# A change to a kernel

A Trainium2 kernel in raw Bass. Each change is traced through the code before it is run; then its result is given, and at the end why.

## The inputs

From the reference program:

~~~python
kernel_name = 'mk_early_fusion_embed_d1_tok_img512_r4_80a040'
~~~

The reference program's inputs, by name, type and shape:

~~~text
x: float32 [4, 128, 50, 3]
x_txt: int32 [4, 512]
L0_tok_W0: float32 [3, 64]
L0_tok_as0: float32 [4, 16]
L0_tok_ad0: float32 [4, 16]
L0_tok_bg0: float32 [64]
L0_tok_R0: float32 [3, 64]
L0_tok_g0: float32 [64]
L0_tok_b0: float32 [64]
L0_tok_W1: float32 [64, 128]
L0_tok_as1: float32 [4, 32]
L0_tok_ad1: float32 [4, 32]
L0_tok_bg1: float32 [128]
L0_tok_R1: float32 [64, 128]
L0_tok_g1: float32 [128]
L0_tok_b1: float32 [128]
L0_tok_W2: float32 [128, 64]
L0_tok_as2: float32 [4, 16]
L0_tok_ad2: float32 [4, 16]
L0_tok_bg2: float32 [64]
L0_tok_R2: float32 [128, 64]
L0_tok_g2: float32 [64]
L0_tok_b2: float32 [64]
L0_tok_fpW: float32 [3200, 128]
L0_tok_fpb: float32 [128]
L0_tok_fng: float32 [128]
L0_tok_fnb: float32 [128]
L0_tok_edge_index: int32 [2, 148]
L0_txt_conv_w: float32 [128, 8000, 3]
L0_attn_in_proj_w: float32 [4, 128, 512]
L0_attn_conv_w: float32 [4, 256, 1, 4]
L0_attn_conv_b: float32 [4, 256]
L0_attn_x_proj_w: float32 [4, 256, 128]
L0_attn_dt_w: float32 [4, 256, 256]
L0_attn_dt_b: float32 [4, 256]
L0_attn_A_log: float32 [4, 256, 64]
L0_attn_D_param: float32 [4, 256]
L0_attn_out_w: float32 [4, 256, 128]
L0_attn_ln_g: float32 [4, 128]
L0_attn_ln_b: float32 [4, 128]
L0_ffn_pos_w: float32 [128, 1, 3]
L0_ffn_pos_b: float32 [128]
L0_ffn_qkv_w: float32 [384, 128]
L0_ffn_qkv_b: float32 [384]
L0_ffn_wo_w: float32 [128, 128]
L0_ffn_wo_b: float32 [128]
~~~

## The kernel

This version passes the check below. Parts that the changes do not touch are left out, as marked.

~~~python
from contextlib import ExitStack
import numpy as np
import concourse.bass as bass
from concourse import mybir
F32 = mybir.dt.float32
BF16 = mybir.dt.bfloat16
I32 = mybir.dt.int32
ALU = mybir.AluOpType
ACT = mybir.ActivationFunctionType
AX = mybir.AxisListType
P = 128
EPS = 1e-5
B, S = 4, 640
TILES = S // P
def embed_stage(nc, T, shared):
    h_tok, x_tok, ident = shared["h_tok"], shared["x_tok"], shared["ident"]
    DM = h_tok.shape[2]
    J = T["xT"].shape[2]
    NE = T["edges"].shape[1]
    H = 4
    CIN = [T["W"][l].shape[0] for l in range(3)]
    COUT = [T["W"][l].shape[1] for l in range(3)]
# ... lines 23 to 28 left out
    RING = 4
    EDGES = 37
# ... lines 31 to 35 left out
    with ExitStack() as ctx:
        def sb(name, shape, dt=F32):
            return ctx.enter_context(nc.sbuf_tensor("g_" + name, shape, dt))
        def ps(name, shape):
            return ctx.enter_context(nc.psum_tensor("g_" + name, shape, F32))
        def sem(name):
            return ctx.enter_context(nc.semaphore("g_" + name))
        ids = sb("ids", [P, 3, NT], I32)
        after = sb("after", [P, NT, DM])
# ... lines 45 to 48 left out
        def at(home, first, *shape):
            size = int(np.prod(shape))
            names = "abc"[:len(shape)]
            part = home[:, first:first + size]
            if len(shape) == 1:
                return part
            return part.rearrange(f"p ({' '.join(names)}) -> p {' '.join(names)}", **dict(zip(names, shape)))
# ... lines 56 to 95 left out
        stats = sb("stats", [P, 2 * J, 6])
        mean = sb("mean", [P, 2 * J])
        rstd = sb("rstd", [P, 2 * J])
# ... lines 99 to 116 left out
        prod_ready, added = sem("prod_ready"), sem("added")
# ... lines 118 to 134 left out
        with nc.Block() as block:
            @block.sync
            def _(sp):
# ... lines 138 to 140 left out
                sp.wait_ge(cleared, 3)
                sp.dma_start(ids_v[:, 1], src).then_inc(ids_loaded, 16)
                sp.dma_start(ids_v[1:P, 0], src[0:P - 1]).then_inc(ids_loaded, 16)
                sp.dma_start(ids_v[0:1, 0, :, 1:JJ], src[P - 1:P, :, 0:JJ - 1]).then_inc(ids_loaded, 16)
                sp.dma_start(ids_v[0:P - 1, 2], src[1:P]).then_inc(ids_loaded, 16)
                sp.dma_start(ids_v[P - 1:P, 2, :, 0:JJ - 1], src[0:1, :, 1:JJ]).then_inc(ids_loaded, 16)
                loads = [(ei_row[:], T["edges"].unsqueeze(0).to_broadcast([P, 2, NE])),
                         (ei_col[:, 0, :], T["edgesT"][0:E1, :]), (ei_col[0:E2, 1, :], T["edgesT"][E1:NE, :])]
                for l in range(3):
                    n = COUT[l]
                    for k in range(2 if l == 1 else 1):
                        at = slice(64 * k, 64 * k + CIN[l])
# ... lines 153 to 162 left out
                for dst, s in loads:
                    sp.dma_start(dst, s).then_inc(loaded, 16)
                with sp.Fori(0, PB) as pb:
                    sp.wait_ge(nrm_ready, pb * (3 * NG) + 1)
                    apart(sp)
                    sp.dma_start(x0T, T["xT"][:, bass.ds(pb * 2, 2)]).then_inc(x_loaded, 16)
                    sp.wait_ge(added, pb * (3 * NE) + (2 * NE + RING))
                    apart(sp)
                    sp.dma_start(fpw, T["fpW"].rearrange("(g p) n -> p g n", p=P)).then_inc(fpw_loaded, 16)
            @block.gpsimd
            def _(pool):
                pool.memset(ids[:], 4 * VOCAB).then_inc(cleared, 1)
                pool.memset(x_tok[:], 0.0).then_inc(cleared, 1)
# ... lines 176 to 182 left out
                for k, dst in ((1, h_tok), (0, x_tok), (2, after)):
                    for n in range(NT):
                        at = n // (TILES - 1) * TILES + 1 + n % (TILES - 1) if k < 2 else n
# ... lines 186 to 191 left out
                with pool.Fori(0, PB) as pb:
                    for l in range(3):
# ... lines 194 to 196 left out
                        with pool.Fori(0, NE // EDGES) as i:
# ... lines 198 to 200 left out
                            for q in range(EDGES):
                                j = pool.snap(src[q], min_val=0, max_val=J - 1)
                                last = q - RING if q >= RING else (EDGES - 1 - q) // RING * RING + q - EDGES
                                pool.wait_ge(added, lp * NE + i * EDGES + last + 1 + RING)
                                C = COUT[l] // H
                                pool.tensor_tensor(
# ... lines 207 to 209 left out
                                    ALU.mult).then_inc(prod_ready, 1)
            @block.scalar
            def _(act):
                act.sem_inc(xT_ready, 1)
                act.wait_ge(loaded, (NLOAD - 1) * 16)
                with act.Fori(0, PB) as pb:
                    for l in range(4):
# ... lines 217 to 219 left out
                        for bb in range(2):
                            with act.Fori(0, NB) as i:
                                def stage(g):
# ... lines 223 to 228 left out
                                    else:
                                        act.wait_ge(tr_ready, (pb * 3 + (l - 1)) * NG + i * BLK + (bb * GR + g + 1) + 1)
                                        w = 2 * P if COUT[l - 1] == P else P
                                        act.activation(xTs[:, r, 0:w], TB[r][:, 0:w], ACT.Gelu,
                                                       scale=gcol[:, l - 1:l], bias=bcol[:, l - 1:l]).then_inc(xT_ready, 1)
# ... lines 234 to 253 left out
                        act.activation(Ef, Ef, ACT.Exp).then_inc(sm_act, 1)
                        act.wait_ge(st_dve, (pb * 3 + l) * N_ST + 5)
                        act.activation(rstd[:], rstd[:], ACT.Sqrt).then_inc(st_act, 1)
                act.wait_ge(end_dve, 3)
                act.activation(rs2[:, 0:B], mv2[:, 0:B, 1], ACT.Sqrt).then_inc(end_act, 1)
                act.wait_ge(end_dve, 12)
                act.activation(rs2[:], mv2[:, :, 1], ACT.Sqrt).then_inc(end_act, 1)
# ... lines 261 to 331 left out
            def _(v):
# ... lines 333 to 335 left out
                done = [0]
                def chain(ins):
                    ins.then_inc(setup, 1)
                    done[0] += 1
                    v.wait_ge(setup, done[0])
                v.wait_ge(ids_loaded, 5 * 16)
                v.tensor_scalar(ids[:, 1, :], ids[:, 1, :], float(VOCAB), None, ALU.add).then_inc(ids_ready, 1)
                v.tensor_scalar(ids[:, 2, :], ids[:, 2, :], float(2 * VOCAB), None, ALU.add).then_inc(ids_ready, 1)
# ... lines 344 to 355 left out
                chain(v.tensor_scalar(perm[0:E2, 1, :], key_r[0:E2], key_c[0:E2, 1:2], 0.0, ALU.is_lt, ALU.add,
                                      accum_out=rank[0:E2, 1:2]))
# ... lines 358 to 360 left out
                v.tensor_copy(colb[0:E2, 1], col[0:E2, 1, :].unsqueeze(2).to_broadcast([E2, 2, P])).then_inc(perm_ready, 1)
# ... lines 362 to 397 left out
                with v.Fori(0, PB) as pb:
                    for l in range(4):
# ... lines 400 to 440 left out
                        scan(F, resetf_f, Ef, ALU.add, ALU.max).then_inc(sm_dve, 1)
# ... lines 442 to 444 left out
                        scan(M, keepr_f, F, ALU.mult, ALU.add, -1).then_inc(sm_dve, 1)
# ... lines 446 to 448 left out
                        scan(F, keepf_f, Ef, ALU.mult, ALU.add).then_inc(sm_dve, 1)
# ... lines 450 to 452 left out
                        scan(M, keepr_f, F, ALU.mult, ALU.add, -1).then_inc(sm_dve, 1)
                        v.wait_ge(sm_dve, D0 + 8)
                        v.reciprocal(M[:], M[:]).then_inc(sm_dve, 1)
# ... lines 456 to 458 left out
                        with v.Fori(0, NE // EDGES) as i:
# ... lines 460 to 462 left out
                            for q in range(EDGES):
                                j = v.snap(dst[q], min_val=0, max_val=J - 1)
                                e = lp * NE + i * EDGES + q
                                v.wait_ge(prod_ready, e + 1)
                                v.wait_ge(added, e + RING)
                                to = av[:, :, bass.ds(j, 1), :].rearrange("p b o c -> p b (o c)")
                                v.tensor_tensor(to, to, prod[:, q % RING, :, 0:n], ALU.add).then_inc(added, 1)
# ... lines 470 to 481 left out
                        v.tensor_tensor(rstd[:], stats[:, :, 2], stats[:, :, 5], ALU.add).then_inc(st_dve, 1)
                        v.wait_ge(st_dve, Q + 1)
                        v.tensor_scalar(mean[:], mean[:], 0.5, None, ALU.mult)
                        v.tensor_tensor(dif[:], dif[:], dif[:], ALU.mult).then_inc(st_dve, 1)
                        v.wait_ge(st_dve, Q + 2)
                        v.tensor_scalar(rstd[:], rstd[:], 1.0 / n, EPS, ALU.mult, ALU.add).then_inc(st_dve, 1)
# ... lines 488 to 490 left out
                        v.tensor_tensor(rstd[:], rstd[:], dif[:], ALU.add).then_inc(st_dve, 1)
                        v.wait_ge(st_act, lp + 1)
                        v.reciprocal(rstd[:], rstd[:]).then_inc(st_dve, 1)
# ... lines 494 to 496 left out
                def link(ins):
                    ins.then_inc(end_dve, 1)
                    ends[0] += 1
                    v.wait_ge(end_dve, ends[0])
                v.wait_ge(hv_ready, B + 1)
                hB = h_tok[:].rearrange("p (b j) c -> p b j c", b=B)
                xB = x_tok[:].rearrange("p (b j) c -> p b j c", b=B)
                hp = hB[:, :, 0, :]
                for b in range(B):
                    ins = v.bn_stats(st2[:, b, :], hp[:, b, :])
                link(ins)
                for b in range(B):
                    ins = v.bn_aggr(mv2[:, b, :], st2[:, b, :])
                link(ins)
                link(v.tensor_scalar(mv2[:, 0:B, 1], mv2[:, 0:B, 1], EPS, None, ALU.add))
                v.wait_ge(end_act, 1)
                link(v.reciprocal(rs2[:, 0:B], rs2[:, 0:B]))
# ... lines 514 to 516 left out
                link(ins)
                link(v.tensor_tensor(hp, hp, fng[:].unsqueeze(1).to_broadcast([P, B, DM]), ALU.mult))
                link(v.tensor_tensor(hp, hp, fnb[:].unsqueeze(1).to_broadcast([P, B, DM]), ALU.add))
# ... lines 520 to 524 left out
                link(v.tensor_tensor(hw, xw, hw, ALU.add))
                link(v.tensor_tensor(hw, hw, aB, ALU.add))
                for t in range(B * TILES):
                    ins = v.bn_stats(st2[:, t, :], h_tok[:, t, :])
                link(ins)
                for t in range(B * TILES):
                    ins = v.bn_aggr(mv2[:, t, :], st2[:, t, :])
                link(ins)
                link(v.tensor_scalar(mv2[:, :, 1], mv2[:, :, 1], EPS, None, ALU.add))
                v.wait_ge(end_act, 2)
                link(v.reciprocal(rs2[:], rs2[:]))
                for t in range(B * TILES):
                    ins = v.tensor_scalar(x_tok[:, t, :], h_tok[:, t, :], mv2[:, t, 0:1], rs2[:, t:t + 1],
                                          ALU.subtract, ALU.mult)
                link(ins)
def mamba_stage(nc, T, shared):
    x_tok, ident = shared["x_tok"], shared["ident"]
    LAYERS, DM = T["in_w"].shape[0], T["in_w"].shape[1]
    DT = T["in_w"].shape[2] // 2 // P
    NST = T["A_log"].shape[2]
    W = DT * S
    KC = T["cwr"].shape[1]
# ... lines 547 to 562 stand in the diff
            return ctx.enter_context(nc.sbuf_tensor("m_" + name, shape, dt))
        def sem(name):
            return ctx.enter_context(nc.semaphore("m_" + name))
        inw = sb("inw", [P, LAYERS, 2 * DT * P])
        convw = sb("convw", [P, LAYERS, KC, DT * P])
        xw = sb("xw", [P, LAYERS, DT, 2 * NST])
        dtw = sb("dtw", [P, LAYERS, DT, DT * P])
        outw = sb("outw", [P, LAYERS, DT, DM])
        convb = sb("convb", [P, LAYERS, DT])
        dtb = sb("dtb", [P, LAYERS, DT])
        dvec = sb("dvec", [P, LAYERS, DT])
        A = sb("A", [P, LAYERS, DT, NST])
        gcol = sb("gcol", [P, LAYERS])
        bcol = sb("bcol", [P, LAYERS])
# ... lines 577 to 584 stand in the diff
        soft = sb("soft", [P, W])
        dt_ = sb("dt", [P, 2, DT, S])
# ... lines 587 to 623 stand in the diff
        def place(q):
            return q // B, q % B
        def pieces(a, b):
            out = []
            while a < b:
                e = min(b, (a // 512 + 1) * 512)
                out.append((a, e))
                a = e
            return out
        with nc.Block() as block:
            @block.sync
            def _(sp):
                for l in range(LAYERS):
                    for dst, src in (
                        (cwrow[:, l], T["cwr"][l:l + 1].to_broadcast([P, KC, DT * P])),
                        (inw[:, l], T["in_w"][l]),
                        (xw[:, l, :, 0:NST], T["xw"][l, :, NST:2 * NST].rearrange("(a k) n -> k a n", k=P)),
                        (xw[:, l, :, NST:], T["xw"][l, :, 0:NST].rearrange("(a k) n -> k a n", k=P)),
                        (dtw[:, l], T["dw"][l].rearrange("(a k) n -> k a n", k=P)),
                        (outw[:, l], T["ow"][l].rearrange("(a k) n -> k a n", k=P)),
                        (convb[:, l], T["cb"][l]),
                        (dtb[:, l], T["db"][l]),
                        (dvec[:, l], T["D"][l]),
                        (A[:, l], T["A_log"][l].rearrange("(a k) n -> k a n", k=P)),
                        (gcol[:, l:l + 1], T["ln_g"][l].unsqueeze(1)),
                        (bcol[:, l:l + 1], T["ln_b"][l].unsqueeze(1)),
                    ):
                        sp.dma_start(dst, src).then_inc(w_loaded[l], 16)
                sp.dma_start(grow[:], T["ln_g"][LAST:LAST + 1, :].to_broadcast([P, DM])).then_inc(w_loaded[LAST], 16)
# ... lines 653 to 660 stand in the diff
                    if n == 0:
                        sp.wait_ge(bc_stored, (p + 1) * 32)
                    if n == STORE and p + 1 < NLB:
# ... lines 664 to 675 stand in the diff
                                       inw[:, l, 0:DT * P].unsqueeze(1).to_broadcast([P, KC, DT * P]), ALU.mult
                                       ).then_inc(convw_ready, 1)
                pool.wait_ge(convw_ready, LAYERS)
                def w_unit(g):
                    p, n = at(g)
                    if n == 0:
                        pool.wait_ge(u_ready, p + 1)
                    pool.wait_ge(bc_loaded[g % UB], (g // UB + 1) * 16)
                    if g >= RH:
                        pool.wait_ge(prod_ready, g - RH + 1)
                        pool.wait_ge(tail_ready, g - RH + 1)
                    pool.tensor_tensor(hs[:, g % RH], u[:, p % 2], BC[:, g % UB:g % UB + 1, 0:S].to_broadcast([P, DT, S]),
                                       ALU.mult).then_inc(w_ready, 1)
                def tail_unit(g):
                    pool.wait_ge(scan_done, 2 * g + 2)
                    if g >= RP:
# ... lines 692 to 698 stand in the diff
                for g in range(UNITS):
                    if g + AHEAD < UNITS:
                        w_unit(g + AHEAD)
                    tail_unit(g)
            @block.scalar
            def _(act):
                for l in range(LAYERS):
# ... lines 706 to 712 stand in the diff
                    def one(d):
                        if n == 0 and d == 0:
                            act.wait_ge(dt_ready, p + 1)
                        if g >= 1:
                            act.wait_ge(scan_done, 2 * (g - 1) + d + 1)
                        act.activation(half[d], dt_[:, p % 2, d], ACT.Exp, scale=A[:, l, d, n:n + 1]).then_inc(da_ready, 1)
                    return one
                def pre_take(q, n):
                    l, b = place(q)
                    if TR <= n < TR + N_TR:
                        k = n - TR
                        act.wait_ge(tr_ready, q * N_TR + k + 1)
                        a, e = 2 * k * P, min(2 * k * P + 2 * P, S)
                        if l == 0:
                            act.copy(xT[:, q % 2, PAD + a:PAD + e], C[:, 0:e - a]).then_inc(tr_taken, 1)
# ... lines 728 to 754 stand in the diff
                        act.wait_ge(dtp_ready, q * N_DTP + k + 1)
                        if q >= 1:
# ... lines 757 to 776 stand in the diff
                        act.activation(soft[:], soft[:], ACT.Exp, scale=-1.0).then_inc(expabs_ready, 1)
                    if n == LNA:
                        act.wait_ge(expabs_ready, q + 1)
                        act.activation(soft[:], soft[:], ACT.Ln, bias=1.0).then_inc(soft_ready, 1)
                def post_take(q, n):
                    l, b = place(q)
# ... lines 783 to 803 stand in the diff
                for g in range(UNITS):
# ... lines 805 to 814 stand in the diff
                        pre_more(p + 1, n)
                    if p >= 1:
                        post_more(p - 1, n)
                for n in range(NST):
                    post_take(NLB - 1, n)
# ... lines 820 to 836 stand in the diff
                        for a2, e2 in ((a, min(e, S)), (max(a, S), e)):
                            if a2 < e2:
                                ins = pe.matmul(Y[:, a2:e2], diagD[:, l, a2 // S, :], xc[:, a2:e2], start=(a2 == a),
                                                stop=False, skip_group_check=True)
                    ins.then_inc(skip_done, 1)
                def pre_piece(q, n):
                    l, b = place(q)
                    xq = xT[:, q % 2, :]
                    if TR <= n < TR + N_TR:
                        k = n - TR
                        if k == 0 and l >= 1:
                            pe.wait_ge(x_ready, (q - B + 1) * TILES)
                        for j in range(2 * k, min(2 * k + 2, TILES)):
                            ins = pe.transpose(C[:, (j - 2 * k) * P:(j - 2 * k + 1) * P], x_tok[:, b * TILES + j, :], ident[:])
                        ins.then_inc(tr_ready, 1)
                        return tr_taken, q * N_TR + k + 1
                    if ZP <= n < ZP + N_ZP:
                        k = n - ZP
                        w = W // N_ZP
                        d, a = k * w // S, k * w % S
                        pe.wait_ge(tr_taken, (q + 1) * N_TR)
                        pe.matmul(C[:, 0:w], inw[:, l, (DT + d) * P:(DT + d + 1) * P], xq[:, PAD + a:PAD + a + w], start=True,
                                  stop=True).then_inc(z_ready, 1)
                        return z_taken, q * N_ZP + k + 1
                    if CV <= n < CV + N_CV:
                        k = n - CV
                        w = W // N_CV
                        d, a = k * w // S, k * w % S
                        pe.wait_ge(convw_ready, l + 1)
                        for t in range(KC):
                            ins = pe.matmul(C[:, 0:w], convw[:, l, t, d * P:(d + 1) * P], xq[:, t + a:t + a + w],
                                            start=(t == 0), stop=(t == KC - 1))
                        ins.then_inc(cv_ready, 1)
                        return cv_taken, q * N_CV + k + 1
# ... lines 871 to 877 stand in the diff
                        ins.then_inc(bcp_ready, 1)
                        return bcp_taken, q * N_BCP + k + 1
                    if DTP <= n < DTP + N_DTP:
                        k = n - DTP
                        o, (a, e) = k // 3, THIRDS[k % 3]
                        for d in range(DT):
                            ins = pe.matmul(C[:, 0:e - a], dtw[:, l, d, o * P:(o + 1) * P], xc[:, d * S + a:d * S + e],
                                            start=(d == 0), stop=(d == DT - 1))
                        ins.then_inc(dtp_ready, 1)
                        return dtp_taken, q * N_DTP + k + 1
                    return None
                def post_piece(q, n):
                    l, b = place(q)
                    if OUT <= n < OUT + TILES:
                        j = n - OUT
                        pe.wait_ge(yz_ready, q + 1)
                        pe.matmul(C[:, 0:DM], xT[:, q % 2, PAD + j * P:PAD + (j + 1) * P], ident[:], start=True, stop=False)
                        for d in range(DT):
                            ins = pe.matmul(C[:, 0:DM], yz[:, d * S + j * P:d * S + (j + 1) * P], outw[:, l, d, :],
                                            start=False, stop=(d == DT - 1))
                        ins.then_inc(out_ready, 1)
                        return out_taken, q * TILES + j + 1
                    return None
                for l in range(LAYERS):
                    pe.wait_ge(w_loaded[l], (NW + (2 if l == LAST else 0)) * 16)
                pe.wait_ge(diag_ready, 1)
                for n in range(NST):
# ... lines 905 to 933 stand in the diff
                        pe.wait_ge(*taken)
            @block.vector
# ... lines 936 to 942 stand in the diff
                ins.then_inc(diag_ready, 1)
                def scan(g, d):
                    if d == 0:
                        v.wait_ge(w_ready, g + 1)
                    v.wait_ge(da_ready, 2 * g + d + 1)
                    v.tensor_tensor_scan(hs[:, g % RH, d, :], half[d], hs[:, g % RH, d, :], 0.0, ALU.mult, ALU.add
                                         ).then_inc(scan_done, 1)
                def mult(g):
                    v.wait_ge(scan_done, 2 * g + 2)
                    v.wait_ge(c_ready, g + 1)
                    if g >= RP:
                        v.wait_ge(sum_done, g - RP + 1)
# ... lines 955 to 960 stand in the diff
                                               ALU.max, ALU.add).then_inc(dt_ready, 1)
                    if n == UMUL:
                        v.wait_ge(dt_ready, q + 1)
                        v.tensor_tensor(u[:, q % 2].rearrange("p d t -> p (d t)"), dt_[:, q % 2].rearrange("p d t -> p (d t)"),
                                        xc[:], ALU.mult).then_inc(u_ready, 1)
                def post_step(q, n):
                    l, b = place(q)
                    xt = x_tok[:, b * TILES:(b + 1) * TILES, :]
# ... lines 969 to 991 stand in the diff
                                        ).then_inc(scaled, 1)
                    if l == LAST and n == SHIFT:
                        v.wait_ge(scaled, b + 1)
                        v.tensor_tensor(xt, xt, brow[:].unsqueeze(1).to_broadcast([P, TILES, DM]), ALU.add
                                        ).then_inc(shifted, 1)
                for n in range(NST):
# ... lines 998 to 1000 left out
                for g in range(UNITS):
                    p, n = at(g)
# ... lines 1003 to 1007 left out
                    if p + 1 < NLB:
# ... lines 1009 to 1011 left out
                for n in range(NST):
                    post_step(NLB - 1, n)
def ffn_stage(nc, T, shared, out):
    h_tok, x_tok, ident = shared["h_tok"], shared["x_tok"], shared["ident"]
    DM = h_tok.shape[2]
    HEADS, HD = 8, DM // 8
    SCALE = float(DM) ** -0.5
    CUT = -3.0e38
    UNITS = TILES * HEADS
    VW = HD + 1
    with ExitStack() as ctx:
        def sb(name, shape, dt=F32):
            return ctx.enter_context(nc.sbuf_tensor("f_" + name, shape, dt))
        def ps(name, shape):
            return ctx.enter_context(nc.psum_tensor("f_" + name, shape, F32))
        def sem(name):
            return ctx.enter_context(nc.semaphore("f_" + name))
# ... lines 1029 to 1042 left out
        stats = sb("stats", [P, TILES, 6])
        mv = sb("mv", [P, TILES, 2])
        rstd = sb("rstd", [P, TILES])
# ... lines 1046 to 1094 left out
        with nc.Block() as block:
            @block.sync
            def _(sp):
                sp.sem_inc(stored, 1)
# ... lines 1099 to 1105 left out
                for dst, src in loads:
                    sp.dma_start(dst, src).then_inc(w_loaded, 16)
                with sp.Fori(0, B) as b:
                    for j in range(TILES):
                        sp.wait_ge(res_ready, b * TILES + (j + 1) + 1)
                        sp.dma_start(out[bass.ds(b, 1), j * P:(j + 1) * P, :].rearrange("o p c -> p (o c)"), res[:, j, :]
                                     ).then_inc(stored, 16)
                sp.wait_ge(stored, B * TILES * 16 + 1)
            @block.gpsimd
            def _(pool):
                pool.memset(own[:], SCALE).then_inc(masked, 1)
# ... lines 1117 to 1125 left out
                pool.tensor_scalar(tap1[:], taps[:, 1:2], 1.0, None, ALU.add).then_inc(pre_pool, 1)
# ... lines 1127 to 1149 left out
            def _(act):
                act.wait_ge(w_loaded, NLOADS * 16)
                with act.Fori(0, B) as b:
                    act.wait_ge(pre_dve, b * N_DVE + 4)
                    act.activation(rstd[:], mv[:, :, 1], ACT.Sqrt).then_inc(pre_act, 1)
                    act.wait_ge(pre_pe, b * N_PE + 1)
                    act.wait_ge(pre_pool, 2)
                    act.copy(xp[:, 1:S + 1], LGf[:, 0:S]).then_inc(pre_act, 1)
                    act.wait_ge(pre_pe, b * N_PE + 3)
                    act.activation(kT[:], PT[:, 0:S], ACT.Identity, bias=kb[:, 0:1]).then_inc(pre_act, 1)
                    def probT_copy(c):
# ... lines 1161 to 1164 left out
                        act.copy(probT[:, k].rearrange("p j q -> p (j q)"), PT[:, 0:S]).then_inc(probT_copied, 1)
# ... lines 1166 to 1172 left out
                    def o_copy(t):
                        act.wait_ge(oT_ready, b * TILES + (t + 1))
                        act.copy(oT[:], R[:, 0:DM]).then_inc(oT_copied, 1)
# ... lines 1176 to 1258 left out
            def _(v):
# ... lines 1260 to 1264 left out
                with v.Fori(0, B) as b:
# ... lines 1266 to 1268 left out
                    v.tensor_tensor(h[:], h_tok[:, bt, :], x_tok[:, bt, :], ALU.add).then_inc(pre_dve, 1)
# ... lines 1270 to 1279 left out
                    v.tensor_scalar(mv[:, :, 1], mv[:, :, 1], EPS, None, ALU.add).then_inc(pre_dve, 1)
                    v.wait_ge(pre_act, b * N_ACT + 1)
                    v.reciprocal(rstd[:], rstd[:]).then_inc(pre_dve, 1)
# ... lines 1283 to 1305 left out
                    def finish_a(t):
                        v.wait_ge(pv_done, b * UNITS + (t + 1) * HEADS)
                        v.reciprocal(rsum[:], Ov[:, :, HD]).then_inc(rsum_ready, 1)
# ... lines 1309 to 1314 left out
                    def finish_b(t):
# ... lines 1316 to 1318 left out
                        v.tensor_tensor(res[:, t, :], R[:, DM:2 * DM], hb[:, t, :], ALU.add).then_inc(res_ready, 1)
# ... lines 1320 to 1345 left out
def build(nc, T, out):
    DM = T["fpW"].shape[1]
    NST = T["A_log"].shape[2]
    with ExitStack() as ctx:
        h_tok = ctx.enter_context(nc.sbuf_tensor("h_tok", [P, B * TILES, DM], F32))
        x_tok = ctx.enter_context(nc.sbuf_tensor("x_tok", [P, B * TILES, DM], F32))
        ident = ctx.enter_context(nc.sbuf_tensor("ident", [P, P], F32))
        sel = ctx.enter_context(nc.sbuf_tensor("sel", [P, NST], BF16))
        blank = ctx.enter_context(nc.semaphore("blank"))
        with nc.Block() as block:
            @block.gpsimd
            def _(pool):
                pool.memset(ident[:], 0.0).then_inc(blank, 1)
                pool.memset(sel[:], 0.0).then_inc(blank, 1)
# ... lines 1360 to 1362 left out
                for n in range(P // NST):
                    pool.wait_ge(blank, 3 + n)
                    pool.affine_select(out=sel[:], in_=sel[:], compare_op=ALU.not_equal, fill=1.0, base=-NST * n,
                                       pattern=[[-1, NST]], channel_multiplier=1).then_inc(blank, 1)
        shared = dict(h_tok=h_tok, x_tok=x_tok, ident=ident, sel=sel)
# ... lines 1368 to 1370 left out
def kernel(**inputs):
# ... lines 1372 to 1404 left out
    T = {k[3:]: nc.dram_tensor(k, v.shape, mybir.dt.from_np(v.dtype), kind="ExternalInput").ap()
# ... lines 1406 to 1411 left out
~~~

## The check

Each version is built for the chip and then run in the instruction-level simulator with its race detector on. The run must end, and the outputs must be finite and agree with the reference within bounds. A version can fail by a data race, a semaphore race, a deadlock, NaN or inf, wrong values, a read of memory that it has not written, or a refusal by the build. The simulator fills memory that was never written with NaN and refuses most reads of bytes that still belong to an earlier tile.

## Change 1, to the kernel above

~~~diff
--- before.py
+++ after.py
@@ -547,16 +547,17 @@
     PAD = KC - 1
     XD = 448
     XP = S - XD
-    UB = 8
+    UB = 6
     RH, RP = 4, 3
     AHEAD = 2
     NLB = LAYERS * B
     UNITS = NLB * NST
     LAST = LAYERS - 1
-    OUT, TR, ZP, CV, BCP, DTP = 1, 6, 9, 13, 23, 26
+    TR, ZP, CV, OUT, BCP, DTP = 1, 4, 8, 16, 25, 28
     N_TR, N_ZP, N_CV, N_BCP, N_DTP = 3, 4, 8, 3, 6
-    SILU, STATS, AGGR, RSTD, NMR, NORM, SCALE, SHIFT = 21, 7, 8, 9, 11, 12, 18, 19
-    ABS, EXPA, LNA, DTS, UMUL, STORE = 32, 33, 34, 36, 37, 40
+    TANHZ, GATEZ, TANHX, GATEX, STORE = 21, 22, 23, 24, 28
+    STATS, RSTD, ABS, EXPA, LNA, DTS, UMUL = 24, 34, 35, 36, 37, 38, 39
+    STEP, SCALE_R, NORM, SCALE, SHIFT = 40, 41, 42, 48, 49
     THIRDS = ((0, 224), (224, 448), (448, S))
     with ExitStack() as ctx:
         def sb(name, shape, dt=F32):
@@ -577,8 +578,8 @@
         grow = sb("grow", [P, DM])
         brow = sb("brow", [P, DM])
         diagD = sb("diagD", [P, LAYERS, DT, P])
-        selF = sb("selF", [NST, NST])
         eps = sb("eps", [P, 1])
+        threehalf = sb("threehalf", [P, 1])
         xT = sb("xT", [P, 2, PAD + S])
         sz = sb("sz", [P, 2, W])
         xc = sb("xc", [P, W])
@@ -587,37 +588,43 @@
         u = sb("u", [P, 2, DT, S])
         yz = sb("yz", [P, W])
         zdt = yz
-        CB = sb("CB", [P, 2, S])
-        BC = sb("BC", [P, UB, S + XP])
+        CB = sb("CB", [P, S])
+        BC = sb("BC", [P, UB, 2 * S])
         hs = sb("hs", [P, RH, DT, S])
         cwrow = hs[:].rearrange("p r d t -> p (r d t)")[:, 0:LAYERS * KC * DT * P].rearrange(
             "p (l q n) -> p l q n", l=LAYERS, q=KC)
         pr = sb("pr", [P, RP, W])
-        stats = sb("stats", [P, TILES, 6])
-        mv = sb("mv", [P, TILES, 2])
+        total = sb("total", [P, TILES])
+        mean = sb("mean", [P, TILES])
+        square = sb("square", [P, DM])
+        ssq = sb("ssq", [P, TILES])
+        var = sb("var", [P, TILES])
+        rs0 = sb("rs0", [P, TILES])
+        step = sb("step", [P, TILES])
         rstd = sb("rstd", [P, TILES])
         nmr = sb("nmr", [P, TILES])
         PS = ctx.enter_context(nc.psum_tensor("m_PS", [P, 4096], F32))
         Y = PS[:, 0:W]
         C = PS[:, 1536:2048]
         half = [PS[:, 2048:2048 + S], PS[:, 3072:3072 + S]]
-        scr = nc.dram_tensor("m_scr", (2, NST, S + XP), F32, kind="Internal").ap()
+        scr = nc.dram_tensor("m_scr", (2, NST, 2 * S), F32, kind="Internal").ap()
         w_loaded = [sem(f"w_loaded{l}") for l in range(LAYERS)]
         a_exp, a_ready, diag_ready, padded = sem("a_exp"), sem("a_ready"), sem("diag_ready"), sem("padded")
-        convw_ready, eps_ready = sem("convw_ready"), sem("eps_ready")
+        convw_ready, eps_ready, halved = sem("convw_ready"), sem("eps_ready"), sem("halved")
         tr_ready, tr_taken, z_ready, z_taken = sem("tr_ready"), sem("tr_taken"), sem("z_ready"), sem("z_taken")
         cv_ready, cv_taken, sz_ready, xc_ready = sem("cv_ready"), sem("cv_taken"), sem("sz_ready"), sem("xc_ready")
         bcp_ready, bcp_taken, dtp_ready, dtp_taken = sem("bcp_ready"), sem("bcp_taken"), sem("dtp_ready"), sem("dtp_taken")
         out_ready, out_taken = sem("out_ready"), sem("out_taken")
         bc_stored = sem("bc_stored")
+        tanhz_ready, tanhx_ready = sem("tanhz_ready"), sem("tanhx_ready")
         abs_ready, expabs_ready, soft_ready = sem("abs_ready"), sem("expabs_ready"), sem("soft_ready")
         dt_ready, u_ready = sem("dt_ready"), sem("u_ready")
         bc_loaded = [sem(f"bc_loaded{k}") for k in range(UB)]
         w_ready, da_ready, scan_done = sem("w_ready"), sem("da_ready"), sem("scan_done")
         c_ready, prod_ready, tail_ready, sum_done = sem("c_ready"), sem("prod_ready"), sem("tail_ready"), sem("sum_done")
         yz_ready, skip_done = sem("yz_ready"), sem("skip_done")
-        stats_ready, mv_ready, lnv_ready, rstd_ready = sem("stats_ready"), sem("mv_ready"), sem("lnv_ready"), sem("rstd_ready")
-        nmr_ready, x_ready, scaled, shifted = sem("nmr_ready"), sem("x_ready"), sem("scaled"), sem("shifted")
+        ln_step = sem("ln_step")
+        x_ready, scaled, shifted = sem("x_ready"), sem("scaled"), sem("shifted")
         NW = 12
         def at(g):
             return g // NST, g % NST
@@ -653,8 +660,8 @@
                 sp.dma_start(brow[:], T["ln_b"][LAST:LAST + 1, :].to_broadcast([P, DM])).then_inc(w_loaded[LAST], 16)
                 def store(q):
                     sp.wait_ge(bcp_taken, (q + 1) * N_BCP)
-                    sp.dma_start(scr[q % 2, :, 0:S], CB[NST:2 * NST, q % 2, :]).then_inc(bc_stored, 16)
-                    sp.dma_start(scr[q % 2, :, S:S + XP], CB[0:NST, q % 2, XD:S]).then_inc(bc_stored, 16)
+                    sp.dma_start(scr[q % 2, :, 0:S], CB[NST:2 * NST, :]).then_inc(bc_stored, 16)
+                    sp.dma_start(scr[q % 2, :, S:2 * S], CB[0:NST, :]).then_inc(bc_stored, 16)
                 store(0)
                 for g in range(UNITS):
                     p, n = at(g)
@@ -664,12 +671,14 @@
                         store(p + 1)
                     if g >= UB:
                         sp.wait_ge(tail_ready, g - UB + 1)
-                    sp.dma_start(BC[:, g % UB, :], scr[p % 2, n:n + 1, :].to_broadcast([P, S + XP])
+                        sp.wait_ge(c_ready, g - UB + 1)
+                    sp.dma_start(BC[:, g % UB, :], scr[p % 2, n:n + 1, :].to_broadcast([P, 2 * S])
                                  ).then_inc(bc_loaded[g % UB], 16)
             @block.gpsimd
             def _(pool):
                 pool.memset(xT[:, :, 0:PAD], 0.0).then_inc(padded, 1)
                 pool.memset(eps[:], EPS).then_inc(eps_ready, 1)
+                pool.memset(threehalf[:], 1.5).then_inc(eps_ready, 1)
                 for l in range(LAYERS):
                     pool.wait_ge(w_loaded[l], (NW + (2 if l == LAST else 0)) * 16)
                     pool.tensor_tensor(convw[:, l], cwrow[:, l],
@@ -692,7 +701,7 @@
                         pool.wait_ge(sum_done, g - RP + 1)
                     pool.tensor_tensor(pr[:, g % RP, :].rearrange("p (d t) -> p d t", d=DT)[:, :, XD:S],
                                        hs[:, g % RH, :, XD:S],
-                                       BC[:, g % UB:g % UB + 1, S:S + XP].to_broadcast([P, DT, XP]), ALU.mult
+                                       BC[:, g % UB:g % UB + 1, S + XD:2 * S].to_broadcast([P, DT, XP]), ALU.mult
                                        ).then_inc(tail_ready, 1)
                 for g in range(AHEAD):
                     w_unit(g)
@@ -706,7 +715,23 @@
                     act.wait_ge(w_loaded[l], (NW + (2 if l == LAST else 0)) * 16)
                     act.activation(A[:, l], A[:, l], ACT.Exp).then_inc(a_exp, 1)
                 act.wait_ge(padded, 1)
-                act.wait_ge(eps_ready, 1)
+                act.wait_ge(eps_ready, 2)
+                act.mul(convb[:], convb[:], 0.5).then_inc(halved, 1)
+                act.wait_ge(halved, 1)
+                done = [0]
+                def link(ins):
+                    ins.then_inc(ln_step, 1)
+                    done[0] += 1
+                def linked():
+                    act.wait_ge(ln_step, done[0])
+                def copy_c(g, taken=None):
+                    p, n = at(g)
+                    act.wait_ge(bc_loaded[g % UB], (g // UB + 1) * 16)
+                    if g >= 1:
+                        act.wait_ge(prod_ready, g)
+                    if taken:
+                        act.wait_ge(*taken)
+                    act.copy(C[:, 0:XD], BC[:, g % UB, S:S + XD]).then_inc(c_ready, 1)
                 def decay(g):
                     p, n = at(g)
                     l, b = place(p)
@@ -728,27 +753,33 @@
                         else:
                             act.activation(xT[:, q % 2, PAD + a:PAD + e], C[:, 0:e - a], ACT.Identity,
                                            scale=gcol[:, l - 1:l], bias=bcol[:, l - 1:l]).then_inc(tr_taken, 1)
+                        return tr_taken, q * N_TR + k + 1
                     if ZP <= n < ZP + N_ZP:
                         k = n - ZP
                         w = W // N_ZP
                         act.wait_ge(z_ready, q * N_ZP + k + 1)
                         if q >= 2:
                             act.wait_ge(yz_ready, q - 1)
-                        act.copy(sz[:, q % 2, k * w:(k + 1) * w], C[:, 0:w]).then_inc(z_taken, 1)
+                        act.activation(sz[:, q % 2, k * w:(k + 1) * w], C[:, 0:w], ACT.Identity, scale=0.5).then_inc(z_taken, 1)
+                        return z_taken, q * N_ZP + k + 1
                     if CV <= n < CV + N_CV:
                         k = n - CV
                         w = W // N_CV
+                        d = k * w // S
                         act.wait_ge(cv_ready, q * N_CV + k + 1)
                         if q >= 1:
                             act.wait_ge(skip_done, q)
-                        act.copy(xc[:, k * w:(k + 1) * w], C[:, 0:w]).then_inc(cv_taken, 1)
+                        act.activation(xc[:, k * w:(k + 1) * w], C[:, 0:w], ACT.Identity, scale=0.5, bias=convb[:, l, d:d + 1]
+                                       ).then_inc(cv_taken, 1)
+                        return cv_taken, q * N_CV + k + 1
                     if BCP <= n < BCP + N_BCP:
                         k = n - BCP
                         a, e = THIRDS[k]
                         act.wait_ge(bcp_ready, q * N_BCP + k + 1)
-                        if q >= 2:
-                            act.wait_ge(bc_stored, (q - 1) * 32)
-                        act.copy(CB[:, q % 2, a:e], C[:, 0:e - a]).then_inc(bcp_taken, 1)
+                        if q >= 1:
+                            act.wait_ge(bc_stored, q * 32)
+                        act.copy(CB[:, a:e], C[:, 0:e - a]).then_inc(bcp_taken, 1)
+                        return bcp_taken, q * N_BCP + k + 1
                     if DTP <= n < DTP + N_DTP:
                         k = n - DTP
                         d, (a, e) = k // 3, THIRDS[k % 3]
@@ -757,20 +788,25 @@
                             act.wait_ge(dt_ready, q)
                         act.activation(zdt[:, d * S + a:d * S + e], C[:, 0:e - a], ACT.Identity, bias=dtb[:, l, d:d + 1]
                                        ).then_inc(dtp_taken, 1)
+                        return dtp_taken, q * N_DTP + k + 1
+                    return None
                 def pre_more(q, n):
                     l, b = place(q)
-                    if n == SILU:
+                    if n == TANHZ:
+                        act.preload_act_table_set("exp_and_others")
                         act.wait_ge(z_taken, (q + 1) * N_ZP)
-                        act.activation(sz[:, q % 2, :], sz[:, q % 2, :], ACT.Silu).then_inc(sz_ready, 1)
+                        if q >= 1:
+                            act.wait_ge(dt_ready, q)
+                        act.activation(soft[:], sz[:, q % 2, :], ACT.Tanh).then_inc(tanhz_ready, 1)
+                    if n == TANHX:
+                        act.wait_ge(sz_ready, q + 1)
                         act.wait_ge(cv_taken, (q + 1) * N_CV)
-                        for d in range(DT):
-                            r = slice(d * S, (d + 1) * S)
-                            act.activation(xc[:, r], xc[:, r], ACT.Silu, bias=convb[:, l, d:d + 1]).then_inc(xc_ready, 1)
+                        act.activation(soft[:], xc[:], ACT.Tanh).then_inc(tanhx_ready, 1)
+                    if n == RSTD:
                         act.preload_act_table_set("natural_log_exp_and_others")
                     if n == ABS:
                         act.wait_ge(dtp_taken, (q + 1) * N_DTP)
-                        if q >= 1:
-                            act.wait_ge(dt_ready, q)
+                        act.wait_ge(xc_ready, q + 1)
                         act.activation(soft[:], zdt[:], ACT.Abs).then_inc(abs_ready, 1)
                     if n == EXPA:
                         act.wait_ge(abs_ready, q + 1)
@@ -783,21 +819,54 @@
                     if OUT <= n < OUT + TILES:
                         j = n - OUT
                         act.wait_ge(out_ready, q * TILES + j + 1)
-                        act.copy(x_tok[:, b * TILES + j, :], C[:, 0:DM]).then_inc(out_taken, 1)
+                        act.activation(x_tok[:, b * TILES + j, :], C[:, 0:DM], ACT.Identity, accum_out=total[:, j:j + 1]
+                                       ).then_inc(out_taken, 1)
+                        return out_taken, q * TILES + j + 1
+                    return None
                 def post_more(q, n):
                     l, b = place(q)
+                    if n == STATS:
+                        act.wait_ge(out_taken, (q + 1) * TILES)
+                        link(act.mul(mean[:], total[:], 1.0 / DM))
+                        linked()
+                        for j in range(TILES):
+                            link(act.activation(square[:], x_tok[:, b * TILES + j, :], ACT.Square, scale=-1.0,
+                                                bias=mean[:, j:j + 1], accum_out=ssq[:, j:j + 1]))
                     if n == RSTD:
-                        act.wait_ge(mv_ready, q + 1)
-                        act.activation(rstd[:], mv[:, :, 1], ACT.Sqrt, bias=eps[:]).then_inc(rstd_ready, 1)
+                        linked()
+                        link(act.activation(var[:], ssq[:], ACT.Identity, scale=1.0 / DM, bias=eps[:]))
+                        linked()
+                        link(act.activation(rs0[:], var[:], ACT.Ln))
+                        linked()
+                        link(act.activation(rs0[:], rs0[:], ACT.Exp, scale=-0.5))
+                    if n == STEP:
+                        linked()
+                        link(act.activation(step[:], rs0[:], ACT.Square))
+                        linked()
+                        link(act.mul(step[:], step[:], -0.5))
+                        linked()
+                        for j in range(TILES):
+                            link(act.activation(step[:, j:j + 1], step[:, j:j + 1], ACT.Identity, scale=var[:, j:j + 1],
+                                                bias=threehalf[:]))
+                    if n == SCALE_R:
+                        linked()
+                        for j in range(TILES):
+                            link(act.activation(rstd[:, j:j + 1], rs0[:, j:j + 1], ACT.Identity, scale=step[:, j:j + 1]))
+                        linked()
+                        link(act.mul(step[:], mean[:], -1.0))
+                        linked()
+                        for j in range(TILES):
+                            link(act.activation(nmr[:, j:j + 1], step[:, j:j + 1], ACT.Identity, scale=rstd[:, j:j + 1]))
                     if NORM <= n < NORM + TILES:
                         j = n - NORM
-                        act.wait_ge(nmr_ready, q + 1)
+                        linked()
                         act.activation(x_tok[:, b * TILES + j, :], x_tok[:, b * TILES + j, :], ACT.Identity,
                                        scale=rstd[:, j:j + 1], bias=nmr[:, j:j + 1]).then_inc(x_ready, 1)
                 for n in range(NST):
                     pre_take(0, n)
                     pre_more(0, n)
                 act.wait_ge(a_ready, 1)
+                copy_c(0, (dtp_taken, N_DTP))
                 for g in range(2):
                     for d in range(DT):
                         decay(g)(d)
@@ -805,10 +874,11 @@
                     p, n = at(g)
                     if g + 2 < UNITS:
                         decay(g + 2)(0)
-                    if p + 1 < NLB:
-                        pre_take(p + 1, n)
-                    if p >= 1:
-                        post_take(p - 1, n)
+                    taken = pre_take(p + 1, n) if p + 1 < NLB else None
+                    if p >= 1 and not taken:
+                        taken = post_take(p - 1, n)
+                    if g + 1 < UNITS:
+                        copy_c(g + 1, taken)
                     if g + 2 < UNITS:
                         decay(g + 2)(1)
                     if p + 1 < NLB:
@@ -820,17 +890,11 @@
                     post_more(NLB - 1, n)
             @block.tensor
             def _(pe):
-                def bcast_c(g):
-                    p, n = at(g)
-                    pe.matmul(C[:, 0:XD], selF[:, n:n + 1].to_broadcast([NST, P]), CB[0:NST, p % 2, 0:XD], start=True,
-                              stop=True).then_inc(c_ready, 1)
-                def sum_n(g, first, last):
-                    for a, e in pieces(0, W)[first:last]:
+                def sum_n(g):
+                    for a, e in pieces(0, W):
                         ins = pe.matmul(Y[:, a:e], ident[:], pr[:, g % RP, a:e], start=False, stop=False,
                                         skip_group_check=True)
-                    if last == 3:
-                        ins.then_inc(sum_done, 1)
-                    return ins
+                    ins.then_inc(sum_done, 1)
                 def skip(p):
                     l, b = place(p)
                     for a, e in pieces(0, W):
@@ -871,7 +935,7 @@
                     if BCP <= n < BCP + N_BCP:
                         k = n - BCP
                         a, e = THIRDS[k]
-                        pe.wait_ge(xc_ready, (q + 1) * DT)
+                        pe.wait_ge(xc_ready, q + 1)
                         for d in range(DT):
                             ins = pe.matmul(C[:, 0:e - a], xw[:, l, d, :], xc[:, d * S + a:d * S + e],
                                             start=(d == 0), stop=(d == DT - 1))
@@ -905,29 +969,23 @@
                     taken = pre_piece(0, n)
                     if taken:
                         pe.wait_ge(*taken)
-                bcast_c(0)
                 for g in range(UNITS):
                     p, n = at(g)
                     pe.wait_ge(prod_ready, g + 1)
-                    taken = pre_piece(p + 1, n) if p + 1 < NLB else None
-                    if p >= 1 and not taken:
-                        taken = post_piece(p - 1, n)
+                    if p + 1 < NLB:
+                        pre_piece(p + 1, n)
+                    if p >= 1:
+                        post_piece(p - 1, n)
                     if n >= 1:
                         pe.wait_ge(tail_ready, g)
-                        sum_n(g - 1, 0, 1)
-                    if taken:
-                        pe.wait_ge(*taken)
-                    if g + 1 < UNITS:
-                        bcast_c(g + 1)
-                    if n >= 1:
-                        sum_n(g - 1, 1, 3)
+                        sum_n(g - 1)
                     if n == 0:
                         if p >= 1:
                             pe.wait_ge(yz_ready, p)
                         skip(p)
                     if n == NST - 1:
                         pe.wait_ge(tail_ready, g + 1)
-                        sum_n(g, 0, 3)
+                        sum_n(g)
                 for n in range(NST):
                     taken = post_piece(NLB - 1, n)
                     if taken:
@@ -936,7 +994,6 @@
             def _(v):
                 v.wait_ge(a_exp, LAYERS)
                 v.tensor_scalar(A[:], A[:], -1.0, None, ALU.mult).then_inc(a_ready, 1)
-                v.tensor_copy(selF[:], shared["sel"][0:NST, :])
                 for l in range(LAYERS):
                     for d in range(DT):
                         ins = v.tensor_scalar(diagD[:, l, d, :], ident[:], dvec[:, l, d:d + 1], None, ALU.mult)
@@ -955,6 +1012,13 @@
                     v.tensor_tensor(pr[:, g % RP, :].rearrange("p (d t) -> p d t", d=DT)[:, :, 0:XD], hs[:, g % RH, :, 0:XD],
                                     C[:, 0:XD].unsqueeze(1).to_broadcast([P, DT, XD]), ALU.mult).then_inc(prod_ready, 1)
                 def pre_step(q, n):
+                    if n == GATEZ:
+                        v.wait_ge(tanhz_ready, q + 1)
+                        v.scalar_tensor_tensor(sz[:, q % 2, :], soft[:], 1.0, sz[:, q % 2, :], ALU.add, ALU.mult
+                                               ).then_inc(sz_ready, 1)
+                    if n == GATEX:
+                        v.wait_ge(tanhx_ready, q + 1)
+                        v.scalar_tensor_tensor(xc[:], soft[:], 1.0, xc[:], ALU.add, ALU.mult).then_inc(xc_ready, 1)
                     if n == DTS:
                         v.wait_ge(soft_ready, q + 1)
                         v.scalar_tensor_tensor(dt_[:, q % 2].rearrange("p d t -> p (d t)"), zdt[:], 0.0, soft[:],
@@ -969,23 +1033,6 @@
                     if n == 0:
                         v.wait_ge(sum_done, (q + 1) * NST)
                         v.tensor_tensor(yz[:], Y, sz[:, q % 2, :], ALU.mult).then_inc(yz_ready, 1)
-                    if n == STATS:
-                        v.wait_ge(out_taken, (q + 1) * TILES)
-                        for j in range(TILES):
-                            ins = v.bn_stats(stats[:, j, :], xt[:, j, :])
-                        ins.then_inc(stats_ready, 1)
-                    if n == AGGR:
-                        v.wait_ge(stats_ready, q + 1)
-                        if q >= 1:
-                            v.wait_ge(rstd_ready, q)
-                        for j in range(TILES):
-                            ins = v.bn_aggr(mv[:, j, :], stats[:, j, :])
-                        ins.then_inc(mv_ready, 1)
-                    if n == NMR:
-                        v.wait_ge(rstd_ready, q + 1)
-                        v.reciprocal(rstd[:], rstd[:]).then_inc(lnv_ready, 1)
-                        v.wait_ge(lnv_ready, q + 1)
-                        v.scalar_tensor_tensor(nmr[:], mv[:, :, 0], -1.0, rstd[:], ALU.mult, ALU.mult).then_inc(nmr_ready, 1)
                     if l == LAST and n == SCALE:
                         v.wait_ge(x_ready, (q + 1) * TILES)
                         v.tensor_tensor(xt, xt, grow[:].unsqueeze(1).to_broadcast([P, TILES, DM]), ALU.mult
~~~

### Trace

1. Hunks, in order.
- Constants: UB 8→6. The slots are now TR 1, ZP 4, CV 8, OUT 16, BCP 25, DTP 28. TANHZ/GATEZ/TANHX/GATEX are 21 to 24, and STORE moves 40→28. LayerNorm steps become STATS 24, RSTD 34, STEP 40, SCALE_R 41, NORM 42, SCALE 48, SHIFT 49.
- Tiles: selF goes and threehalf comes. CB loses its double buffer. BC rows become 2*S. The stats tiles are replaced by total, mean, square, ssq, var, rs0, step. scr rows become 2*S.
- Semaphores: halved, tanhz_ready, tanhx_ready and ln_step are added; stats_ready, mv_ready, lnv_ready, rstd_ready and nmr_ready go.
- Sync: store writes both full halves from a single CB; each load that reuses a slot also waits on c_ready.
- Pool: memset of threehalf; the tail reads BC at S+XD.
- Scalar: convb is halved; copy_c writes C from BC; the take functions return a pair; Tanh replaces Silu; LayerNorm runs on this engine.
- Tensor: bcast_c and the per-unit taken waits go; sum_n takes all pieces.
- Vector: GATEZ and GATEX are added; the bn steps go.

2. Bank of C. C is columns 1536:2048, which is bank 3 exactly. Y is 0:1280 in banks 0 to 2, and the halves start at 2048 and 3072. May a tensor write meet copy_c? In unit g tensor waits `pe.wait_ge(prod_ready, g + 1)`, so mult(g) has read C. The scalar engine reads the piece, then copy_c(g+1) waits `prod_ready` ≥ g+1 and `act.wait_ge(*taken)`. Tensor's next piece waits prod_ready g+2, which needs mult(g+1), which needs c_ready g+2. The chain PE→ACT→DVE→PE covers the dropped waits. The slot ranges 1–3, 4–7, 8–15, 16–20, 25–27 and 28–33 are disjoint, so one piece per unit holds.

3. Preamble. Tensor waits each taken pair there; copy_c(0) waits dtp_taken 6 and bc_loaded[0] ≥ 16. store(0) waits bcp_taken 3, given by the preamble takes at n = 25 to 27. That path ends cleanly.

4. BC reuse. Load g reuses slot g%6. Readers of unit g-6 are w_unit and the tail (pool), closed by tail_ready g-5, and copy_c, closed by the new `sp.wait_ge(c_ready, g - UB + 1)`. For g = 6 both counts are 1. Each slot has its own semaphore, as the Trainium skill's DMA page asks for slots in flight.

5. CB reuse. With one buffer, the BCP take for q=1 waits `bc_stored` ≥ 32, which is both stores of q=0. No store of q=1 can add to that count, since it waits bcp_taken 6. Closed.

6. Store timing. Does load 28 depend on something that needs load 28? In sync, unit g runs `if n == STORE and p + 1 < NLB:` then `store(p + 1)`, and only then the load of g. For p=0, n=28, store(1) waits `bcp_taken, (q + 1) * N_BCP` = 6. The preamble gives 3; units 25, 26 and 27 give 4, 5, 6. So load 28 issues only after the scalar engine's pre_take(1, 27) in unit 27. At the old STORE of 40 with BCP ending at 25 there were many units between.

7. Scalar engine at g = 27. The order is `decay(g + 2)(0)`, then `taken = pre_take(p + 1, n)`. decay(29)(0) runs `act.wait_ge(scan_done, 2 * (g - 1) + d + 1)` with g=29, d=0: scan_done ≥ 57. Units 0 to 27 contribute 56 scans, two each, so the 57th must be scan(28, 0).

8. What scan(28, 0) needs. It runs `v.wait_ge(w_ready, g + 1)` = 29, the 29th w_unit, w_unit(28). That waits `bc_loaded[g % UB], (g // UB + 1) * 16`: slot 4, value 80. Loads into slot 4 are units 4, 10, 16, 22 and 28, so 80 needs load 28.

9. The cycle. Load 28 ← store(1) ← bcp_taken 6 ← pre_take(1, 27) ← decay(29)(0), earlier in the same scalar queue ← scan_done 57 ← scan(28, 0) ← w_ready 29 ← bc_loaded[4] 80 ← load 28. Can another increment break it? bcp_taken comes only from the BCP take, and w_ready only from w_unit in pool order. The scalar engine's queue is strict FIFO by the Trainium skill's tensor-engine page, and waits block the issuing sequencer. Vector lines 1003 to 1007 are left out, but scan's own waits are printed, so their order does not matter to this cycle.

10. Is the old code free of the same cycle? There BCP ended at 25 and load 40 was held by a take from unit 25, fourteen units back. In the new version the load is held by unit 27's take, while the scan of unit 28 must finish before that take. The finding stands: one unit too late.

11. Does anything fail before unit 27? soft: TANHZ of q=1 waits dt_ready 1; TANHX waits sz_ready, so GATEZ has read soft; ABS waits xc_ready. xc: CV of q=1 waits `skip_done` 1, and UMUL's read precedes it through u_ready, w_ready and scan_done, which decay has waited for. sz for q=1 is the other half, and its first write needs no yz wait. convb: `act.wait_ge(halved, 1)` follows its write. threehalf and eps are both covered by `eps_ready, 2`. The xc_ready count is now one per q, matching `q + 1`. No fault turns up here.

12. LayerNorm chain. link counts with linked() between dependent groups; post_more first runs with p ≥ 1, which is past unit 27 and never reached. accum_out into total is waited through out_taken.

13. Space. BC grows 26624→30720 bytes per partition, CB loses 2560, square adds 512; the growth is about 2 KiB.

14. Weighing. The cycle of step 9 depends on no timing and is met in layer unit 0 at n = 27, before any LayerNorm step. Nothing earlier is broken on the printed lines. The run is forecast to stop with sync waiting on bcp_taken 6, scalar on scan_done 57, vector on w_ready 29 and pool on bc_loaded[4].

Verdict before the run: it deadlocks (chance of passing: 3 in 100).

### Result

The version deadlocked.

~~~text
DeadlockException: Deadlock detected!
simulate(): machine quiescent with 6 timeline(s) still parked — deadlock:
  Core 0: ACT waits for DVE, DVE waits for PL, PL waits for SP, SP waits for ACT.
  The program has branches, so an instruction said to be still to come may never run.
  Core 0: ACT is stuck at I-21367 (Activation, kernel.py:743): m_scan_done (Sem173) is 56 and must be >= 57. DVE I-37922 (TensorScalarPtr, kernel.py:1005) would add 1, but comes 1 instruction after I-37921, where DVE is stuck; 1991 more instructions would add to it.
  Core 0: DVE is stuck at I-37921 (EventSemaphore, just before kernel.py:1005): m_w_ready (Sem171) is 28 and must be >= 29. PL I-14032 (TensorTensor, kernel.py:696) would add 1, but comes 1 instruction after I-14031, where PL is stuck; 995 more instructions would add to it.
  Core 0: PL is stuck at I-14031 (EventSemaphore, just before kernel.py:696): m_bc_loaded4 (Sem169) is 64 and must be >= 80. SP I-10792 (DMACopy, kernel.py:675) would add 16, but comes 3 instructions after I-10788, where SP is stuck; 165 more instructions would add to it.
  Core 0: SP is stuck at I-10788 (DMACopy, kernel.py:663): m_bcp_taken (Sem152) is 5 and must be >= 6. ACT I-21370 (TensorCopy, kernel.py:781) would add 1, but comes 2 instructions after I-21367, where ACT is stuck; 42 more instructions would add to it.
  ... the rest is left out
~~~

## Trying a fix

Steps 6 to 9 found it: SP's m_bcp_taken 5/6, ACT's scan_done 56/57, DVE's w_ready 28/29, PL's bc_loaded4 64/80; STORE 28 set it off. A second slot slip: TR before OUT overwrites `xT[:, q % 2]` of p-1, which OUT still reads. Both slots must move.

~~~diff
--- before.py
+++ after.py
@@ -554,7 +554,7 @@
     UNITS = NLB * NST
     LAST = LAYERS - 1
-    TR, ZP, CV, OUT, BCP, DTP = 1, 4, 8, 16, 25, 28
+    OUT, TR, ZP, CV, BCP, DTP = 1, 6, 9, 13, 25, 28
     N_TR, N_ZP, N_CV, N_BCP, N_DTP = 3, 4, 8, 3, 6
-    TANHZ, GATEZ, TANHX, GATEX, STORE = 21, 22, 23, 24, 28
+    TANHZ, GATEZ, TANHX, GATEX, STORE = 21, 22, 23, 24, 40
     STATS, RSTD, ABS, EXPA, LNA, DTS, UMUL = 24, 34, 35, 36, 37, 38, 39
     STEP, SCALE_R, NORM, SCALE, SHIFT = 40, 41, 42, 48, 49
~~~

Load 40 follows load 39, which waits for tail 33, so the take of unit 27 is past; the store still precedes the next block's loads. OUT at 1 to 5 reads the old xT half before TR at 6 to 8, and CV ends at 20, before TANHZ. No space is added. Left-out vector order and the untested LayerNorm chain on the scalar engine, with `square` rewritten without waits, are the main remaining risks. Chance of passing: 80 in 100.

The patched version failed with a data race.

~~~text
RaceCondition: Single-core race (core 0)
WRITE(m_square) without proper synchronization with prior op WRITE(m_square) which is Activation instruction #1097, but this WRITE is only synchronized with Activation instructions through #1096.
Prior Instruction I-21919 : ACT Activation wait:S[m_ln_step]>=1 out=[dt.float32@m_square_set:[[128, 128], [1, 128]], dt.float32@m_ssq_set:[[5, 128], [1, 1]]] in=[dt.float32@x_tok_set:[[2560, 128], [1, 128]], dt.float32@m_mean_set:[[5, 128], [1, 1]], -1, 0] func=ActivationFunctionType.Square  update:S[m_ln_step]++1
Current Instruction I-21920 : ACT Activation out=[dt.float32@m_square_set:[[128, 128], [1, 128]], dt.float32@m_ssq_set+1:[[5, 128], [1, 1]]] in=[dt.float32@x_tok_set+128:[[2560, 128], [1, 128]], dt.float32@m_mean_set+1:[[5, 128], [1, 1]], -1, 0] func=ActivationFunctionType.Square  update:S[m_ln_step]++1
~~~

### A second try, on top of the first

The deadlock of the first try is gone: the run reached the first STATS step, past unit 27, and another fault that it hid now shows. At n = 24 of the second block, `link(act.mul(mean[:], total[:], 1.0 / DM))` brings m_ln_step to 1, and the linked() before the loop waits for it. All five Square passes then write the one `square` tile. Pass 0, I-21919, waits for that 1; pass 1, I-21920, carries no wait, so its write to m_square is synchronized only through activation #1096, not #1097. The change's single scratch tile and unlinked loop set this off. Each pass must wait for the previous one's increment, so linked() goes inside the loop; a tile per pass would take more space. The other loops under link() write disjoint columns, and dependent groups have linked() between them.

~~~diff
--- before.py
+++ after.py
@@ -831,4 +831,5 @@
                         linked()
                         for j in range(TILES):
+                            linked()
                             link(act.activation(square[:], x_tok[:, b * TILES + j, :], ACT.Square, scale=-1.0,
                                                 bias=mean[:, j:j + 1], accum_out=ssq[:, j:j + 1]))
~~~

Pass j now waits for ln_step to count pass j-1, which orders every write to `square`; the last pass is counted by linked() at RSTD. Each wait names an increment already issued on the same queue, so no cycle and no space is added. The steps from RSTD to NORM have not run yet: their numerics, the Ln and Exp route with one Newton step, and the left-out lines remain the risk. Chance of passing: 83 in 100.

The patched version passed the check.

The first try's run showed the deadlock gone; that deadlock was change 1's, not the first try's own. The passing run confirms linked() inside the Square loop. The patch cures that fault (not run on a chip). No printed line reads `square`, so the order of its writes changes no output on those lines; the added wait answers the race check. A tile per pass would separate the writes too. The passing run tested STORE, the OUT/TR order and the loop together, so the xT repair is not proven alone.

## Why change 1 failed

The deciding rule shows in the message: each queue stops at its first unmet wait. The Trainium skill adds that the scalar queue is strict FIFO. The passing kernel had the same store-before-load order, protected by `STORE` 40. No timing enters the cycle, so a chip would hang as well (not run).

The rule behind the first try's race: on the scalar engine, queue order alone does not synchronize two writes of the same bytes; between them there must be a wait that, directly or through other waits, shows the earlier one complete, or an explicit drain.

The trace in hindsight. The forecast was right, and steps 6 to 9 decided it. Step 10 has a false detail, "fourteen units back": old BCP was 23 to 25 and load 40 is fifteen units after 25. The verdict does not rest on it.

The trace missed a later fault, which no run showed: with TR at 1 and OUT at 16 in the same pass p, the blocks p-1 and p+1 share a parity of xT, so TR of q+2 overwrites `xT[:, q % 2, ...]` before OUT of q reads it. The patched version has OUT 1 and TR 6. Step 12 also passed over five writes of one `square[:]` with no wait between them; the first try's run stopped there with a race, and the patched version waits between them.

Steps 7 and 9 did rest on left-out lines, the scan calls in the vector loop. Step 9 is wrong that their order does not matter: only d == 0 waits on w_ready, so scan's printed waits alone do not make scan(28, 0) the 57th. The message, with the vector engine stuck on w_ready, confirms the assumed order.

To carry over. When slot numbers in an interleaved schedule move, count how far other engines run ahead: a store placed in front of a load must need only work that finishes without that load or any behind it in the queue. Recheck too which step last reads a double-buffered half before the next writer's slot, and whether a scratch tile that a loop rewrites has a wait between its writes.
